# Output stores moved from the gpsimd queue to the sync queue, edge-scatter schedule shifted to the last eight tiles of layer 1, and the last tile's finish reordered with the range checks

A Trainium2 kernel in raw Bass, reviewed for correctness before it was run.

## The reference

~~~python
import numpy as np
import jax
import jax.numpy as jnp
def _softmax(x, axis=-1):
    return jax.nn.softmax(x, axis=axis)
def _gelu(x):
    return jax.nn.gelu(x, approximate=True)
def _silu(x):
    return jax.nn.silu(x)
def _sigmoid(x):
    return jax.nn.sigmoid(x)
def _layernorm(x, axis=-1, eps=1e-05):
    m = jnp.mean(x, axis=axis, keepdims=True)
    v = jnp.var(x, axis=axis, keepdims=True)
    return (x - m) / jnp.sqrt(v + eps)
def _scatter_add(tgt, idx, src, axis=0):
    return tgt.at[idx].add(src)
def _segment_sum(src, seg, n):
    return jax.ops.segment_sum(src, seg, n)
kernel_name = 'mk_gnn_resnorm_d2_gnn_r32_375d34'
def setup_inputs(seed: int=0):
    np.random.seed(seed)
    _w = jnp.asarray
    def _rec_inputs():
        import jax
        import jax.numpy as jnp
        _gk = jax.random.key(seed)
        x = -0.0003713 + 1 * jax.random.normal(jax.random.fold_in(_gk, 1), (3125, 256), jnp.float32)
        _s = jax.random.randint(jax.random.fold_in(_gk, 2), (25000,), 0, 3125, jnp.int32)
        _d = jax.random.randint(jax.random.fold_in(_gk, 3), (25000,), 0, 3125, jnp.int32)
        _loop = jnp.arange(3125, dtype=jnp.int32)
        src = jnp.concatenate([_s, _d, _loop])
        dst = jnp.concatenate([_d, _s, _loop])
        _o = jnp.argsort(dst, stable=True)
        src = src[_o]
        dst = dst[_o]
        edge_weight = -0.000423496 + 0.100023 * jax.random.normal(jax.random.fold_in(_gk, 12), (53125,), jnp.float32)
        return (x, src, dst, edge_weight)
    x, src, dst, edge_weight = _rec_inputs()
    def _L0_gnn_setup():
        import jax, jax.numpy as jnp
        import numpy as np
        N_NODES = 50000
        N_EDGES = 25000
        D = 256
        L = 3
        key = jax.random.key(seed)
        k1, k2, k3, k4, k5 = jax.random.split(key, 5)
        features = jax.random.normal(k1, (N_NODES, D), dtype=jnp.float32)
        scale = 1.0 / np.sqrt(D)
        W_self = jax.random.normal(k2, (L, D, D), dtype=jnp.float32) * scale
        W_neigh = jax.random.normal(k3, (L, D, D), dtype=jnp.float32) * scale
        bias = jnp.zeros((L, D), dtype=jnp.float32)
        src = jax.random.randint(k4, (N_EDGES,), 0, N_NODES, dtype=jnp.int32)
        dst = jax.random.randint(k5, (N_EDGES,), 0, N_NODES, dtype=jnp.int32)
        return {'features': features, 'W_self': W_self, 'W_neigh': W_neigh, 'bias': bias, 'src': src, 'dst': dst}
    _L0_gnn_all = _L0_gnn_setup()
    _L0_gnn_in = {k: v for k, v in _L0_gnn_all.items() if k in ('W_self', 'W_neigh', 'bias')}
    del _L0_gnn_all
    def _L1_gnn_setup():
        import jax, jax.numpy as jnp
        import numpy as np
        BLOCK_DIMS = [8] * 32
        def _mask_indices():
            d = sum(BLOCK_DIMS)
            mask = np.ones((d, d), dtype=np.int8)
            off = 0
            for b in BLOCK_DIMS:
                mask[off:off + b, off:off + b] = 0
                off += b
            rows, cols = np.nonzero(mask)
            return (d, rows.astype(np.int32), cols.astype(np.int32))
        key = jax.random.key(seed)
        k1, k2 = jax.random.split(key)
        d, rows, cols = _mask_indices()
        N = 15625
        X = jax.random.normal(k1, (N, d), dtype=jnp.float32)
        w_est = 0.1 * jax.random.normal(k2, (rows.shape[0],), dtype=jnp.float32)
        return {'X': X, 'w_est': w_est, 'rows': jnp.asarray(rows), 'cols': jnp.asarray(cols)}
    _L1_gnn_all = _L1_gnn_setup()
    _L1_gnn_in = {k: v for k, v in _L1_gnn_all.items() if k in ()}
    del _L1_gnn_all
    return {'x': x, 'src': src, 'dst': dst, 'edge_weight': edge_weight, 'L0_gnn_W_self': _L0_gnn_in['W_self'], 'L0_gnn_W_neigh': _L0_gnn_in['W_neigh'], 'L0_gnn_bias': _L0_gnn_in['bias']}
def reference(x, src, dst, edge_weight, L0_gnn_W_self, L0_gnn_W_neigh, L0_gnn_bias):
    import jax
    import jax.numpy as jnp
    def _L0_gnn_ref(features, W_self, W_neigh, bias, src, dst):
        import jax, jax.numpy as jnp
        import numpy as np
        N_NODES = 50000
        N_EDGES = 25000
        D = 256
        L = 3
        n = features.shape[0]
        ones = jnp.ones(src.shape[0], dtype=features.dtype)
        deg = jax.ops.segment_sum(ones, dst, num_segments=n)
        inv_deg = jnp.where(deg > 0, 1.0 / jnp.maximum(deg, 1.0), 0.0)[:, None]
        h = features
        for l in range(L):
            agg = jax.ops.segment_sum(h[src], dst, num_segments=n) * inv_deg
            h = h @ W_self[l] + agg @ W_neigh[l] + bias[l]
            if l < L - 1:
                h = jax.nn.relu(h)
        return h
    def _L1_gnn_ref(X, w_est, rows, cols):
        import jax, jax.numpy as jnp
        import numpy as np
        BLOCK_DIMS = [8] * 32
        def _mask_indices():
            d = sum(BLOCK_DIMS)
            mask = np.ones((d, d), dtype=np.int8)
            off = 0
            for b in BLOCK_DIMS:
                mask[off:off + b, off:off + b] = 0
                off += b
            rows, cols = np.nonzero(mask)
            return (d, rows.astype(np.int32), cols.astype(np.int32))
        d = X.shape[1]
        W = jnp.zeros((d, d), dtype=X.dtype).at[rows, cols].set(w_est)
        return X @ W
    x = _layernorm(x + _L0_gnn_ref(x, L0_gnn_W_self, L0_gnn_W_neigh, L0_gnn_bias, src, dst), axis=-1)
    x = _layernorm(x + _L1_gnn_ref(x, edge_weight, src, dst), axis=-1)
    return x
_drawn_inputs = setup_inputs
def setup_inputs(seed=0):
    import zlib
    import numpy as np
    out = dict(_drawn_inputs(seed))
    spreads = {'L0_gnn_bias': (0.0, 0.1)}
    factors = {}
    for name, (base, spread) in spreads.items():
        noise = np.random.default_rng([zlib.crc32(name.encode()), seed]).standard_normal(out[name].shape)
        drawn = base * np.exp(spread * noise) if base else spread * noise
        out[name] = jnp.asarray(drawn.astype(out[name].dtype))
    for name, factor in factors.items():
        out[name] = (out[name] * factor).astype(out[name].dtype)
    return out
~~~

## The kernel before

This version passed the check below.

Parts that the change does not touch are left out, as marked.

~~~python
from contextlib import ExitStack
import concourse.bass as bass
from concourse import mybir
ALU = mybir.AluOpType
ACT = mybir.ActivationFunctionType
AX = mybir.AxisListType
F32 = mybir.dt.float32
F16 = mybir.dt.float16
BF16 = mybir.dt.bfloat16
I32 = mybir.dt.int32
N = 3125
D = 256
E = 53125
LAYERS = 3
NP = 125
NT = N // NP
G5 = 5
NG = N // G5
GT = NG // NT
WIN = 128
ROWS = E // NP
KT = D // 128
LO = 2048.0
CHUNKS = (7, 6, 6, 6)
CW = max(CHUNKS)
STARTS = [sum(CHUNKS[:c]) for c in range(len(CHUNKS))]
BANKS = (4, 3, 3, 3, 3, 3, 3, 3)
BANK_STARTS = [sum(BANKS[:u]) for u in range(len(BANKS))]
NB_TILE = len(BANKS)
NB_ROW = G5 * NB_TILE
NC_ROW = G5 * len(CHUNKS)
BUILD_SUMS = 22
EARLY_BANKS = 4
GW = 56
GH = GW // 2
GS = 7
NL = 9
LW = 15 * NL
EPS = 1e-5
MAGIC = 12582912.0
HI_MAX = 60000.0
SLOTS = 3
WINDOWS_AT = 10
def before(v, period, slots):
    if v >= slots:
        return v - slots
    last = (period - 1) - ((period - 1 - v) % slots)
    return last - period
def after(engine, sem, count):
    if isinstance(count, int) and count <= 0:
        return
    engine.wait_ge(sem, count)
class Steps:
    def __init__(self, engine, sem):
        self.engine, self.sem, self.base, self.start, self.k = engine, sem, 0, 0, 0
# ... lines 56 to 68 left out
def build(nc, x, pairs, dst, heads, ew, w_self, w_neigh, bias, bias_cols, out, feat_t, g_feat, g_matrix):
    with ExitStack() as ctx:
        def sb(name, shape, dt):
            return ctx.enter_context(nc.sbuf_tensor(name, shape, dt))
        def ps(name, shape):
            return ctx.enter_context(nc.psum_tensor(name, shape, F32))
        def sem(name):
            return ctx.enter_context(nc.semaphore(name))
# ... lines 77 to 109 left out
        ramp_d = late[:, 768:768 + D]
        slot_no = early[0:GW, 2048:2048 + WIN]
        tmp, tmp_i = counts_mem[:, :].bitcast(F32), counts_mem[:, :].bitcast(I32)
        def area(base, k, n, view=tmp):
# ... lines 114 to 129 left out
        work = hot_mem[:, :].bitcast(F32)
        same = hot_mem[0:GW, 0:NL * WIN].rearrange("p (i n) -> p i n", n=WIN)
        win_k, last = hot_mem[0:GW, 1152:1152 + LW], hot_mem[0:GW, 1288:1288 + LW]
        win_v, win_q = work[0:GW, 712:712 + WIN], work[0:GW, 840:840 + WIN]
        factor = work[:, 712:712 + D].bitcast(BF16).rearrange("p (q f) -> p q f", q=2)
        turned = work[:, 968:968 + 3 * GW].rearrange("p (q g) -> p q g", q=3)
        hot_j = work[:, 1136:1136 + 5 * GW // 2].bitcast(BF16).rearrange("p (g j) -> p g j", j=5)
        parts = hot_mem[:, 2552:2552 + 15 * GW].bitcast(BF16).rearrange("p (q g j) -> p q g j", q=3, j=5)
        part = work[:, 1696:1696 + GW // 2].bitcast(BF16)
        rest_of = [rest[:, 0, :], rest[:, 1, :], work[0:NP, 1276:1276 + D]]
        ut_sb = work[:, 0:2 * D].rearrange("p (q k n) -> p q k n", q=2, k=KT)[:, :, :, 0:NP]
        res_sb = work[0:NP, 512:512 + 2 * D].rearrange("p (q f) -> p q f", q=2)
        agg = [ps(f"agg{q}", [128, 512]) for q in range(3)]
        own = [ps(f"own{q}", [128, 512]) for q in range(2)]
# ... lines 144 to 153 left out
        x_loaded = [sem(f"x_loaded{q}") for q in range(SLOTS)]
        out_stored = [sem(f"out_stored{q}") for q in range(2)]
        constants, pool_step = sem("constants"), sem("pool_step")
        rows_at, windows_at = sem("rows_at"), sem("windows_at")
# ... lines 158 to 171 left out
        own_read = sem("own_read")
        var2_ok, root2_ok, res_ok = sem("var2_ok"), sem("root2_ok"), sem("res_ok")
        x_tiles = x.rearrange("(r p b) f -> r p b f", r=G5, p=NP)
        out_tiles = out.rearrange("(r p b) f -> r p b f", r=G5, p=NP)
        self_w = w_self.rearrange("l (k p) n -> l p k n", p=128)
        neigh_w = w_neigh.rearrange("l (k p) n -> l p k n", p=128)
        def wide_slot(q):
            return feat_in[:, q, :] if q < SLOTS else feat_out[:, (2, 0)[q - SLOTS], :]
        def h_of(layer, b):
            return rest[:, 1, :] if layer == 2 and b % G5 == 4 else h_sb[:, b % G5 % 2, :]
        def halves(slot):
            return slot[:, 0:KT * NP].rearrange("p (k n) -> p k n", k=KT)
# ... lines 184 to 190 left out
        def loaded(n, j, b):
            if n % 2:
                return per_row[b % SLOTS] * (G5 * (n // 2) + j) + b // SLOTS + 1 + G5 * ((n + 1) // 2)
            return (per_row[b] * G5 * (n // 2) if b < SLOTS else 0) + G5 * ((n + 1) // 2) + j + 1
        def rows(engine, body):
            body(0)
# ... lines 197 to 226 left out
        def _(sp):
            sp.dma_start(heads_i, heads.rearrange("(a r) -> a r", a=1).broadcast_to([NP, ROWS])
                         ).then_inc(heads_in, 16)
            def load_x(j, b):
                after(sp, feat_read, G5 * j + b - G5 + 1)
                sp.dma_start(wide_slot(b)[0:NP, :], x_tiles[j, :, b, :]).then_inc(feat_loaded[b], 16)
            def store_x(j):
                for b in range(G5):
                    sp.wait_ge(xt_kept, G5 * j + b + 1)
                    sp.dma_start(feat_t[0, G5 * j + b], x_turned[:, b, :]).then_inc(x_turned_stored[b], 16)
                    if j + 1 < G5:
                        load_x(j + 1, b)
            load_x(0, 0)
            sp.dma_start(wn[:, :, :], neigh_w[0]).then_inc(wn_in, 16)
            for b in range(1, G5):
                load_x(0, b)
            sp.dma_start(bias_t[:, :, :], bias_cols).then_inc(bias_in, 16)
            sp.dma_start(ws[:, :, :], self_w[0]).then_inc(ws_in, 16)
            for j in range(G5):
                store_x(j)
            def store_h(layer, tile):
                q = tile % G5 % SLOTS
                sp.wait_ge(ht_kept, NT * layer + tile + 1)
                sp.dma_start(feat_t[layer + 1, tile], feat_out[:, q, 0:KT * NP]).then_inc(feat_stored[q], 16)
            def load_features(layer, n):
                def load(j):
                    if n == 1:
                        for q in range(G5 if j == 0 else 0):
                            sp.wait_ge(x_turned_stored[q], 16 * G5)
                    elif n % 2 == 0:
                        for q in range(SLOTS):
                            sp.wait_ge(feat_stored[q], 16 * per_row[q] * (G5 * (layer - 1) + j + 1))
                    for b in range(G5):
                        q, slot = b % SLOTS, feat_in[:, b % SLOTS, :]
                        if n % 2 == 0:
                            q, slot = b, wide_slot(b)
                            if j > 0:
                                sp.wait_ge(feat_read, NT * n + G5 * (j - 1) + b + 1)
                            elif b < SLOTS:
                                sp.wait_ge(feat_read, NT * n + before(b, G5, SLOTS) + 1)
                            else:
                                out_q = (2, 0)[b - SLOTS]
                                sp.wait_ge(feat_stored[out_q], 16 * per_row[out_q] * G5 * layer)
                        elif j == 0 and b < SLOTS:
                            sp.wait_ge(feat_read, NT * n - G5 + b + 1)
                        else:
                            sp.wait_ge(feat_read, NT * n + G5 * j + before(b, G5, SLOTS) + 1)
                        sp.dma_start(slot[:, 0:KT * NP], feat_t[layer, G5 * j + b]).then_inc(feat_loaded[q], 16)
                        if n % 2 and layer + 1 < LAYERS and G5 * j + b >= 4:
                            store_h(layer, G5 * j + b - 4)
                        if n % 2 == 0 and (j, b) in ((0, 2), (1, 1)):
                            store_h(layer - 1, NT - 2 + j)
                        if n == 5:
                            if j == 0 and b < SLOTS:
                                sp.wait_ge(feat_read, NT * n)
                                sp.wait_ge(feat_stored[b], 16 * per_row[b] * G5 * (LAYERS - 1))
                            after(sp, h_ok, 2 * NT + G5 * j + before(b, G5, SLOTS) + 1)
                            sp.dma_start(feat_out[0:NP, b % SLOTS, :], x_tiles[j, :, b, :]
                                         ).then_inc(x_loaded[b % SLOTS], 16)
                for j in range(G5):
                    load(j)
            for layer in range(LAYERS):
                if layer:
                    load_features(layer, 2 * layer)
                    sp.wait_ge(feat_read, 2 * NT * layer)
                    sp.dma_start(ws[:, :, :], self_w[layer]).then_inc(ws_in, 16)
                load_features(layer, 2 * layer + 1)
                if layer + 1 < LAYERS:
                    store_h(layer, NT - 4)
                    store_h(layer, NT - 3)
                    sp.wait_ge(feat_read if layer else msg_ok, NT * (2 * layer + 1))
                    sp.dma_start(wn[:, :, :], neigh_w[layer + 1]).then_inc(wn_in, 16)
        @block.gpsimd
        def _(pool):
            nc.gpsimd.memset(ident[:, :], 0.0).then_inc(pool_step, 1)
            nc.gpsimd.iota(thr_i, pattern=[[NG, 5]], base=0, channel_multiplier=G5).then_inc(constants, 1)
            nc.gpsimd.iota(ramp, pattern=[[1, NP], [0, CW]], base=0, channel_multiplier=0,
                           allow_small_or_imprecise_dtypes=True).then_inc(constants, 1)
            pool.wait_ge(pool_step, 1)
            nc.gpsimd.affine_select(out=ident[:, :], in_=ident[:, :], compare_op=ALU.not_equal, fill=1.0,
                                    base=0, pattern=[[-1, 128]], channel_multiplier=1).then_inc(constants, 1)
            nc.gpsimd.memset(squares[:, :], 0.0).then_inc(range_seen, 1)
            nc.gpsimd.memset(square[:, :], 0.0).then_inc(range_seen, 1)
            for t in range(5):
                pool.wait_ge(rows_at, t + 1)
                nc.gpsimd.indirect_dma_start(
                    out=found_i[:, t, :], out_offset=None, in_=dst[0:E].rearrange("(r n) -> r n", n=NP),
                    in_offset=bass.IndirectOffsetOnAxis(ap=row_i[:, t:t + 1], axis=0),
                    bounds_check=ROWS - 1, oob_is_err=False).then_inc(found_in[t], 16)
            for t in range(5):
                pool.wait_ge(windows_at, t + 1)
                nc.gpsimd.indirect_dma_start(
                    out=win_flat[:, t, :], out_offset=None, in_=pairs,
# ... lines 320 to 325 left out
            def see_tile(layer, j, b):
                at = 2 * (NT * layer + G5 * j + b)
                pool.wait_ge(hi_ok, NT * layer + G5 * j + b + 1)
                pool.wait_ge(range_seen, at + 2)
                tile = messages[:, G5 * j + b, 0:D]
                nc.gpsimd.tensor_tensor(square[:, :], tile, tile, ALU.mult).then_inc(range_seen, 1)
                pool.wait_ge(range_seen, at + 3)
                nc.gpsimd.tensor_tensor(squares[:, :], squares[:, :], square[:, :], ALU.add).then_inc(range_seen, 1)
            def see_range(layer):
                def row(j):
                    for b in range(G5):
                        see_tile(layer, j, b)
                rows(pool, row)
            nc.gpsimd.memset(lo_scale, LO).then_inc(pool_step, 1)
            pool.wait_ge(pool_step, 2)
            def low(j):
                for b in range(G5):
                    pool.wait_ge(rest_ok, G5 * j + b + 1)
                    nc.gpsimd.tensor_tensor(messages[:, G5 * j + b, D:2 * D], rest_all[:, G5 * j + b, :], lo_scale,
                                            ALU.mult).then_inc(lo_ok, 1)
            rows(pool, low)
            see_range(0)
            pool.wait_ge(hot_ok, NC_ROW * G5)
            nc.gpsimd.iota(slot_no, pattern=[[1, WIN]], base=1, channel_multiplier=0,
                           allow_small_or_imprecise_dtypes=True).then_inc(late_ok, 1)
            nc.gpsimd.iota(ramp_d, pattern=[[1, D]], base=0, channel_multiplier=0,
                           allow_small_or_imprecise_dtypes=True).then_inc(late_ok, 1)
            pool.dma_start(bias_row, bias[LAYERS - 1:LAYERS, :].broadcast_to([NP, D])).then_inc(bias_row_in, 16)
            see_range(1)
            pool.wait_ge(bias_row_in, 16)
            def store_out(j, b):
                j, b = (j - 1, b + G5) if b < 0 else (j, b)
                pool.wait_ge(res_ok, G5 * j + b + 1)
                pool.dma_start(out_tiles[j, :, b, :], res_sb[:, b % 2, :]).then_inc(out_stored[b % 2], 16)
            def add_bias(j):
                for b in range(G5):
                    q = b % SLOTS
                    pool.wait_ge(x_loaded[q], 16 * nth(0, j, b))
                    nc.gpsimd.tensor_tensor(feat_out[0:NP, q, :], feat_out[0:NP, q, :], bias_row,
                                            ALU.add).then_inc(xb_ok, 1)
                    if not (isinstance(j, int) and b < 2):
                        store_out(j, b - 2)
                    see_tile(2, j, b)
            rows(pool, add_bias)
            store_out(G5, -2)
            store_out(G5, -1)
            pool.wait_ge(out_stored[0], 16 * 15)
            pool.wait_ge(out_stored[1], 16 * 10)
            nc.gpsimd.memset(square[:, :], 0.0).then_inc(special_done, 1)
            def general_path():
                nc.gpsimd.iota(g_ramp, pattern=[[1, N]], base=0, channel_multiplier=0,
                               allow_small_or_imprecise_dtypes=True).then_inc(g_const, 1)
                nc.gpsimd.iota(g_part, pattern=[[0, 1]], base=0, channel_multiplier=1).then_inc(g_const, 1)
                nc.gpsimd.memset(g_zero, 0.0).then_inc(g_zeroed, 1)
                pool.wait_ge(g_zeroed, 1)
                nc.gpsimd.memset(g_rows[:, D:D + 1], 1.0).then_inc(g_const, 1)
                nc.gpsimd.memset(g_c[:, 31:32], 0.0).then_inc(g_carried, 1)
                with pool.Fori(0, ROWS) as r:
                    pool.wait_ge(g_w_in, r * 16 + 16)
                    pool.wait_ge(g_idx_ok, r + 1)
                    pool.wait_ge(g_carried, r + 1)
                    nc.gpsimd.tensor_tensor(g_c[:, 31:32], g_zero[:, 0:1], g_zero[:, 0:1], ALU.add
                                            ).then_inc(g_carried, 1)
                    nc.gpsimd.indirect_dma_start(
                        out=g_matrix, out_offset=bass.IndirectOffsetOnAxis(ap=g_idx[:, 0:1], axis=0),
                        in_=g_w, in_offset=None, bounds_check=D * D - 1, oob_is_err=False).then_inc(g_scat, 16)
                for layer in range(LAYERS):
                    with pool.Fori(0, ROWS) as r:
                        pool.wait_ge(g_got, r + (layer * ROWS + 1))
                        pool.wait_ge(g_carried, r + ((layer + 1) * ROWS + 1))
                        nc.gpsimd.tensor_tensor(g_c[:, 31:32], g_zero[:, 0:1], g_zero[:, 0:1], ALU.add
                                                ).then_inc(g_carried, 1)
                        nc.gpsimd.indirect_dma_start(
                            out=g_rows[:, 0:D], out_offset=None, in_=x if layer == 0 else g_feat[layer - 1],
                            in_offset=bass.IndirectOffsetOnAxis(ap=g_idx[:, 0:1], axis=0),
                            bounds_check=N - 1, oob_is_err=False).then_inc(g_hot_rows, 16)
            if_general(pool, general_path)
        @block.tensor
        def _(pe):
            pe.wait_ge(constants, 3)
            pe.wait_ge(wn_in, 16)
            def first_messages(j):
                def message(j, b):
                    j, b = (j - 1, b + G5) if b < 0 else (j, b)
                    pe.wait_ge(xt_kept, G5 * j + b + 1)
                    after(pe, rest_ok, G5 * j + b - G5 + 1)
# ... lines 412 to 415 left out
                for b in range(G5):
# ... lines 417 to 422 left out
                    ins.then_inc(feat_read, 1)
                    if not (isinstance(j, int) and b == 0):
                        message(j, b - 1)
                return message
# ... lines 427 to 464 left out
            def aggregate(layer):
# ... lines 466 to 474 left out
                def turn_edges():
                    pe.wait_ge(edges_ok, 1)
                    for q, window in enumerate((win_w, win_s, win_j)):
                        ins = nc.tensor.transpose(turn[1][:, q * GW:(q + 1) * GW], window[0:GW, :],
                                                  ident[0:GW, 0:GW])
                    ins.then_inc(edges_turned, 1)
                def scatter(g):
# ... lines 482 to 489 left out
                def row(j, build=False, edges=False, scattering=False):
                    for b in range(G5):
                        tile = NT * layer + G5 * j + b
                        lagged = not (isinstance(j, int) and j == 0 and b == 0)
                        read, base = (own_read, 0) if layer == 2 else (h_ok, NT * layer)
                        after(pe, read, base + G5 * j + before(b, G5, 3) + 1)
                        if build:
                            pe.wait_ge(kept, NB_ROW * (j + 1))
                        g = 0
                        for q in range(NT):
                            if not lagged and q in (0, 4):
                                pe.wait_ge(lo_ok, NT * (layer + 1) - (3 if q == 0 else 0))
                            ins = nc.tensor.matmul(agg[b % 3][0:NP, :], counts[:, G5 * q + b, bass.ds(j * NP, NP)],
                                                   messages[:, q, :], start=(q == 0), stop=(q == NT - 1))
                            if q == NT - 1:
                                ins.then_inc(agg_ok, 1)
                            if q == 6:
                                pe.wait_ge(feat_loaded[b % SLOTS], 16 * loaded(n, j, b))
                                after(pe, read, base + G5 * j + before(b, G5, 2) + 1)
                                for k in range(KT):
                                    ins = nc.tensor.matmul(own[b % 2][0:NP, 0:D], halves(feat_in[:, b % SLOTS, :])[:, k, :],
                                                           ws[:, k, :], start=(k == 0), stop=(k == KT - 1))
                                ins.then_inc(feat_read, 1)
                            if q == (18 if layer == 2 else 12) and lagged:
                                turn_h(layer, j, b - 1)
                            if q == 10 and layer == 2 and not (isinstance(j, int) and j == 0 and b < 2):
                                mix_h(j, b - 2)
                            if q == 23 and edges and b == 0:
                                turn_edges()
                            if scattering and q >= 10 and q % 2 == 0 and (q - 10) // 2 < GS and not (j == 3 and b == 0):
                                first = (G5 * (j - 3) + b - 1) * GS
                                if first < GW:
                                    scatter(first + (q - 10) // 2)
                            while build and g < GT and g * BUILD_SUMS < (q + 1) * GT:
                                count(j + 1, b, g)
                                g += 1
                pe.wait_ge(ws_in, 16 * (layer + 1))
                if layer == 0:
                    row(0, build=True)
                    with pe.Fori(1, G5 - 1) as j:
                        row(j, build=True)
                    pe.wait_ge(kept, NB_ROW * G5)
                    row(G5 - 1)
                elif layer == 1:
                    row(0)
                    with pe.Fori(1, 3) as j:
                        row(j)
                    row(3, edges=True, scattering=True)
                    row(4, scattering=True)
                else:
                    rows(pe, row)
                if layer == 2:
# ... lines 542 to 547 left out
            def messages_of(layer):
                n = 2 * layer
                pe.wait_ge(wn_in, 16 * (layer + 1))
                def row(j):
                    first = isinstance(j, int) and j == 0
                    for b in range(G5):
                        if first and b == 0:
                            pe.wait_ge(h_ok, NT * layer - 1)
                        if first and b == 3:
                            turn_h(layer - 1, G5, -1)
                        pe.wait_ge(feat_loaded[b], 16 * loaded(n, j, b))
# ... lines 559 to 570 left out
            def general_path():
# ... lines 572 to 577 left out
                for layer in range(LAYERS):
# ... lines 579 to 587 left out
                    with pe.Fori(0, NT) as t:
# ... lines 589 to 595 left out
                        ins.then_inc(g_turned, 1)
                        pe.wait_ge(g_kept, at if layer < 2 else t * 2 + (2 * NT + 1))
                        for q in range(4):
                            ins = nc.tensor.matmul(own[0][0:NP, 0:D], g_t[:, q, :], (ws, wn)[q // 2][:, q % 2, :],
# ... lines 600 to 614 left out
        def _(act):
# ... lines 616 to 619 left out
            def first_row(j):
                def hi(j, b):
                    j, b = (j - 1, b + G5) if b < 0 else (j, b)
                    act.wait_ge(msg_ok, G5 * j + b + 1)
                    hi_of(0, j, b)
                for b in range(G5):
# ... lines 626 to 629 left out
                    nc.scalar.activation(x_turned[:, b, :], turn[b % 2][:, 0:KT * NP],
                                         ACT.Copy).then_inc(xt_kept, 1)
                    if not (isinstance(j, int) and b == 0):
                        hi(j, b - 1)
                return hi
# ... lines 635 to 658 left out
            def keep_h(layer, j, b):
                j, b = (j - 1, b + G5) if b < 0 else (j, b)
                q, t = b % SLOTS, NT * layer + G5 * j + b
                act.wait_ge(h_turned, t + 1)
# ... lines 663 to 667 left out
            def keep_both(j):
                for b in range(G5):
                    if not (isinstance(j, int) and b == 0):
                        keep_counts(j + 1, b, range(EARLY_BANKS))
                        keep_h(0, j, b - 1)
# ... lines 673 to 721 left out
            def general_path():
# ... lines 723 to 734 left out
                for layer in range(LAYERS):
# ... lines 736 to 742 left out
                    with act.Fori(0, NT) as t:
                        act.dma_start(g_h, feat[bass.ds(t * NP, NP), :]).then_inc(g_tile_in, 16)
                        act.dma_start(g_x, x[bass.ds(t * NP, NP), :]).then_inc(g_tile_in, 16)
                        for q in range(2 if layer == 2 else 1):
                            act.wait_ge(g_turned, t + (NT * layer + 1) if layer < 2 else t * 2 + (2 * NT + 1 + q))
                            n = 4 if q == 0 else 2
                            nc.scalar.activation(g_t[:, 0:n, :],
# ... lines 750 to 761 left out
        def _(dve):
# ... lines 763 to 792 left out
            def split_rows(layer):
# ... lines 794 to 800 left out
                def row(j):
                    for b in range(G5):
# ... lines 803 to 805 left out
                        v.tensor_tensor(rest_of[b % 3], msg[b][0:NP, 0:D], messages[:, tile, 0:D],
                                        ALU.subtract).then_inc(rest_ok, 1)
                        if not (isinstance(j, int) and b == 0):
                            low(j, b - 1)
                rows(dve, row)
# ... lines 811 to 854 left out
            def make_hot(j, w, degrees=False):
# ... lines 856 to 863 left out
                ins.then_inc(hot_ok, 1)
                if degrees and w > 1 and w - 2 < 3 * G5:
                    degree_of(2 + (w - 2) // G5, (w - 2) % G5)
            for w in range(NC_ROW):
# ... lines 868 to 883 left out
            def row0(j, last=False):
                step.row(j, 2 * G5)
                for b in range(G5):
                    for w in range(4 * b + 2, 4 * b + 6):
                        if w < NC_ROW:
                            make_hot(j + 1, w)
                        elif not last:
                            make_hot(j + 2, w - NC_ROW)
                    make_h(0, j, b).then_inc(h_ok, 1)
# ... lines 893 to 904 left out
            step(v.memset(win_k, 0.0))
            step(v.tensor_scalar(win_v, win_j[0:GW, :], 0.0, None, ALU.is_ge))
            step(v.scalar_tensor_tensor(out=win_v, in0=win_s[0:GW, :], scalar=float(D), in1=win_v,
                                        op0=ALU.is_lt, op1=ALU.mult))
            step(v.scalar_tensor_tensor(out=win_q, in0=win_s[0:GW, :], scalar=5.0, in1=win_j[0:GW, :],
                                        op0=ALU.mult, op1=ALU.add))
            step(v.scalar_tensor_tensor(out=win_k[:, 0:WIN], in0=win_q, scalar=1.0, in1=win_v,
# ... lines 912 to 914 left out
            def last_use(i):
                mine = win_k[:, bass.ds(i, NL)].unsqueeze(2).broadcast_to([GW, NL, WIN])
                theirs = win_k[:, 0:WIN].unsqueeze(1).broadcast_to([GW, NL, WIN])
                step(v.tensor_tensor(same, mine, theirs, ALU.is_equal))
                step(v.tensor_tensor(same, same, slot_no.unsqueeze(1).broadcast_to([GW, NL, WIN]), ALU.mult))
                step(v.tensor_reduce(last[:, bass.ds(i, NL)], same, AX.X, ALU.max))
            def make_factor(g):
# ... lines 922 to 937 left out
            dve.wait_ge(win_w_in, 16)
            v.tensor_tensor(win_w[0:GW, :], win_w[0:GW, :], last[:, 0:WIN], ALU.mult).then_inc(edges_ok, 1)
            def join_parts(half):
                dve.wait_ge(scattered, GH * (half + 1))
                n = min(5 * GH, D - half * 5 * GH)
                for k, bank in enumerate((mix, turn[1])):
                    v.tensor_reduce(w1[:, k, bass.ds(half * 5 * GH, n)],
                                    bank[:, 0:3 * 5 * GH].rearrange("p (q c) -> p c q", q=3)[:, 0:n, :],
                                    AX.X, ALU.add).then_inc(w1_ok, 1)
            for t in range(3 * G5, NT):
                if t == 3 * G5 + 1:
                    dve.wait_ge(act_step, 1)
                    for j in range(5):
                        ins = v.tensor_scalar(hot_j[:, :, j], turned[:, 2, :], float(j), None, ALU.is_equal)
                    step(ins)
                    for q in range(3):
                        step(v.tensor_copy(part, turned[:, 0, :]))
                        step(v.tensor_tensor(parts[:, q], hot_j,
                                             part.unsqueeze(2).broadcast_to([128, GW, 5]), ALU.mult))
                        if q < 2:
                            step(v.tensor_tensor(turned[:, 0, :], turned[:, 0, :], part, ALU.subtract))
                first = (t - 3 * G5 - 1) * GS
                if first == GH:
                    join_parts(0)
                if 0 <= first < GW:
                    for g in range(first, first + GS):
                        make_factor(g)
                make_h(1, t // G5, t % G5).then_inc(h_ok, 1)
            join_parts(1)
            step.done()
            split_rows(2)
            def norm(value, at, t, var, root):
                step(v.bn_stats(small[:, at:at + 6], value))
                v.memset(small[:, 60:61], 0.0)
                v.bn_aggr(small[:, at + 6:at + 8], small[:, at:at + 6]).then_inc(var, 1)
                dve.wait_ge(root, t + 1)
                step(v.reciprocal(small[:, at + 9:at + 10], small[:, at + 8:at + 9]))
            def nth2(j, b):
                return (3, 2)[b % 2] * j + b // 2 + 1
            def finish(j, b):
                j, b = (j - 1, b + G5) if b < 0 else (j, b)
                t = G5 * j + b
                r = res_sb[:, b % 2, :]
                dve.wait_ge(mixed, t + 1)
                after(dve, out_stored[b % 2], 16 * (nth2(j, b) - 1))
                v.tensor_tensor(r, h_of(2, b), mix[0:NP, 0:D], ALU.add).then_inc(out_ok, 1)
                dve.wait_ge(out_ok, t + 1)
                norm(r, 12, t, var2_ok, root2_ok)
                v.tensor_scalar(r, r, small[:, 18:19], small[:, 21:22], ALU.subtract, ALU.mult).then_inc(res_ok, 1)
            def row2(j):
                step.row(j, 7 * G5)
                if not isinstance(j, int):
                    step.start = step.start - 2
                for b in range(G5):
                    t = G5 * j + b
                    make_h(2, j, b).then_inc(own_read, 1)
                    dve.wait_ge(own_read, t + 1)
                    z = h_of(2, b)
                    dve.wait_ge(xb_ok, t + 1)
                    step(v.tensor_tensor(z, z, feat_out[0:NP, b % SLOTS, :], ALU.add))
                    norm(z, 0, t, var_ok, root_ok)
                    v.tensor_scalar(z, z, small[:, 6:7], small[:, 9:10], ALU.subtract, ALU.mult).then_inc(h_ok, 1)
                    if not (isinstance(j, int) and b == 0):
                        finish(j, b - 1)
            row2(0)
            with dve.Fori(1, G5) as j:
                row2(j)
            step.base, step.k = step.base + 5 * 7 * G5 - 2, 0
            step.start = step.base
            dve.wait_ge(range_seen, 2 * NT * LAYERS + 2)
            step(v.tensor_reduce(small[:, 42:43], squares[:, :], AX.X, ALU.add))
            step(v.tensor_scalar(small[:, 42:43], small[:, 42:43], HI_MAX * HI_MAX, None, ALU.is_lt))
            step(v.scalar_tensor_tensor(out=small[:, 43:44], in0=small[:, 41:42], scalar=1.0,
                                        in1=small[:, 42:43], op0=ALU.add, op1=ALU.subtract))
            step(v.tensor_reduce(small[:, 44:45], degree[:, :], AX.X, ALU.add))
            v.memset(small[:, 45:46], 1.0).then_inc(checks_ok, 1)
            finish(G5, -1)
            dve.wait_ge(checked, 1)
            step(v.tensor_scalar(small[0:1, 46:47], turn[1][0:1, 1:2], float(E), None, ALU.not_equal))
            step(v.tensor_scalar(small[0:1, 47:48], turn[1][0:1, 0:1], 0.0, None, ALU.is_gt))
            step(v.tensor_tensor(small[0:1, 46:47], small[0:1, 46:47], small[0:1, 47:48], ALU.max))
            v.tensor_copy(general[0:1, 0:1], small[0:1, 46:47]).then_inc(general_ok, 1)
            def general_path():
                dve.wait_ge(g_const, 3)
                one = Steps(dve, g_step)
                one(v.tensor_copy(g_c[:, 0:1], g_part))
                one(v.tensor_scalar(g_later, g_ramp[:, 0:NP], g_c[:, 0:1], None, ALU.is_gt))
                one.done()
                per = 7
                with dve.Fori(0, ROWS) as r:
                    one.row(r, per)
                    dve.wait_ge(g_pair_in, r * 16 + 16)
                    one(v.tensor_copy(g_c[:, 1:3], g_pair))
                    one(v.tensor_scalar(g_c[:, 3:5], g_c[:, 1:3], float(D), None, ALU.is_lt))
                    one(v.tensor_tensor(g_c[:, 3:4], g_c[:, 3:4], g_c[:, 4:5], ALU.mult))
# ... lines 1033 to 1055 left out
                for layer in range(LAYERS):
# ... lines 1057 to 1071 left out
                    dve.wait_ge(g_added, (layer + 1) * ROWS * NT)
                    per = 3 if layer < 2 else 9
                    with dve.Fori(0, NT) as t:
                        one.row(t, per)
# ... lines 1076 to 1079 left out
                        v.tensor_scalar(g_mean, g_sum[:, t, 0:D], g_c[:, 3:4], None, ALU.mult).then_inc(g_mean_ok, 1)
                        dve.wait_ge(g_prod, at if layer < 2 else t * 2 + (2 * NT + 1))
                        one(v.tensor_tensor(g_st, own[0][0:NP, 0:D], g_bias[:, layer * D:(layer + 1) * D], ALU.add))
                        if layer < 2:
                            v.tensor_scalar(g_st, g_st, 0.0, None, ALU.max).then_inc(g_st_ok, 1)
                        else:
                            dve.wait_ge(g_tile_in, at * 32)
                            one(v.tensor_tensor(g_st, g_st, g_x, ALU.add))
# ... lines 1088 to 1099 left out
_OUT = (N, D)
def kernel(x, src, dst, edge_weight, L0_gnn_W_self, L0_gnn_W_neigh, L0_gnn_bias):
# ... lines 1102 to 1119 left out
    args = [nc.dram_tensor(k, v.shape, mybir.dt.from_np(v.dtype), kind="ExternalInput").ap()
            for k, v in arrays.items()]
    out = nc.dram_tensor("out", _OUT, F32, kind="ExternalOutput").ap()
    feat_t = nc.dram_tensor("feat_t", (LAYERS, NT, 128, KT * NP), F32, kind="Internal").ap()
    g_feat = [nc.dram_tensor(f"g_feat{q}", (N, D), F32, kind="Internal").ap() for q in range(LAYERS - 1)]
    g_matrix = nc.dram_tensor("g_matrix", (D * D, 1), F32, kind="Internal").ap()
# ... lines 1126 to 1128 left out
~~~

## The change

The change takes the output stores off the gpsimd queue, so that the bias adds and range checks no longer wait on finished tiles. The sync queue issues each store four tiles behind its loads. The edge scatter for the second matrix starts one tile later, giving the vector engine a whole tile to build its one-hot and split operands, and the edge transposes are issued earlier in tile 15. The vector engine finishes and releases the last output tile before it waits for the range totals.

~~~diff
--- before.py
+++ after.py
@@ -33,8 +33,9 @@
 EARLY_BANKS = 4
 GW = 56
 GH = GW // 2
 GS = 7
+SCATTER_FROM = NT - GW // GS
 NL = 9
 LW = 15 * NL
 EPS = 1e-5
 MAGIC = 12582912.0
@@ -247,8 +248,12 @@
             def store_h(layer, tile):
                 q = tile % G5 % SLOTS
                 sp.wait_ge(ht_kept, NT * layer + tile + 1)
                 sp.dma_start(feat_t[layer + 1, tile], feat_out[:, q, 0:KT * NP]).then_inc(feat_stored[q], 16)
+            def store_out(tile):
+                j, b = divmod(tile, G5)
+                sp.wait_ge(res_ok, tile + 1)
+                sp.dma_start(out_tiles[j, :, b, :], res_sb[:, b % 2, :]).then_inc(out_stored[b % 2], 16)
             def load_features(layer, n):
                 def load(j):
                     if n == 1:
                         for q in range(G5 if j == 0 else 0):
@@ -282,8 +287,10 @@
                                 sp.wait_ge(feat_stored[b], 16 * per_row[b] * G5 * (LAYERS - 1))
                             after(sp, h_ok, 2 * NT + G5 * j + before(b, G5, SLOTS) + 1)
                             sp.dma_start(feat_out[0:NP, b % SLOTS, :], x_tiles[j, :, b, :]
                                          ).then_inc(x_loaded[b % SLOTS], 16)
+                            if G5 * j + b >= 4:
+                                store_out(G5 * j + b - 4)
                 for j in range(G5):
                     load(j)
             for layer in range(LAYERS):
                 if layer:
@@ -295,8 +302,10 @@
                     store_h(layer, NT - 4)
                     store_h(layer, NT - 3)
                     sp.wait_ge(feat_read if layer else msg_ok, NT * (2 * layer + 1))
                     sp.dma_start(wn[:, :, :], neigh_w[layer + 1]).then_inc(wn_in, 16)
+            for tile in range(NT - 4, NT):
+                store_out(tile)
         @block.gpsimd
         def _(pool):
             nc.gpsimd.memset(ident[:, :], 0.0).then_inc(pool_step, 1)
             nc.gpsimd.iota(thr_i, pattern=[[NG, 5]], base=0, channel_multiplier=G5).then_inc(constants, 1)
@@ -352,24 +361,16 @@
                            allow_small_or_imprecise_dtypes=True).then_inc(late_ok, 1)
             pool.dma_start(bias_row, bias[LAYERS - 1:LAYERS, :].broadcast_to([NP, D])).then_inc(bias_row_in, 16)
             see_range(1)
             pool.wait_ge(bias_row_in, 16)
-            def store_out(j, b):
-                j, b = (j - 1, b + G5) if b < 0 else (j, b)
-                pool.wait_ge(res_ok, G5 * j + b + 1)
-                pool.dma_start(out_tiles[j, :, b, :], res_sb[:, b % 2, :]).then_inc(out_stored[b % 2], 16)
             def add_bias(j):
                 for b in range(G5):
                     q = b % SLOTS
                     pool.wait_ge(x_loaded[q], 16 * nth(0, j, b))
                     nc.gpsimd.tensor_tensor(feat_out[0:NP, q, :], feat_out[0:NP, q, :], bias_row,
                                             ALU.add).then_inc(xb_ok, 1)
-                    if not (isinstance(j, int) and b < 2):
-                        store_out(j, b - 2)
                     see_tile(2, j, b)
             rows(pool, add_bias)
-            store_out(G5, -2)
-            store_out(G5, -1)
             pool.wait_ge(out_stored[0], 16 * 15)
             pool.wait_ge(out_stored[1], 16 * 10)
             nc.gpsimd.memset(square[:, :], 0.0).then_inc(special_done, 1)
             def general_path():
@@ -513,13 +514,13 @@
                             if q == (18 if layer == 2 else 12) and lagged:
                                 turn_h(layer, j, b - 1)
                             if q == 10 and layer == 2 and not (isinstance(j, int) and j == 0 and b < 2):
                                 mix_h(j, b - 2)
-                            if q == 23 and edges and b == 0:
+                            if q == 16 and edges and b == 0:
                                 turn_edges()
-                            if scattering and q >= 10 and q % 2 == 0 and (q - 10) // 2 < GS and not (j == 3 and b == 0):
-                                first = (G5 * (j - 3) + b - 1) * GS
-                                if first < GW:
+                            if scattering and q >= 10 and q % 2 == 0 and (q - 10) // 2 < GS:
+                                first = (G5 * j + b - SCATTER_FROM) * GS
+                                if first >= 0:
                                     scatter(first + (q - 10) // 2)
                             while build and g < GT and g * BUILD_SUMS < (q + 1) * GT:
                                 count(j + 1, b, g)
                                 g += 1
@@ -955,9 +956,9 @@
                         step(v.tensor_tensor(parts[:, q], hot_j,
                                              part.unsqueeze(2).broadcast_to([128, GW, 5]), ALU.mult))
                         if q < 2:
                             step(v.tensor_tensor(turned[:, 0, :], turned[:, 0, :], part, ALU.subtract))
-                first = (t - 3 * G5 - 1) * GS
+                first = (t - SCATTER_FROM) * GS
                 if first == GH:
                     join_parts(0)
                 if 0 <= first < GW:
                     for g in range(first, first + GS):
@@ -1003,16 +1004,16 @@
             with dve.Fori(1, G5) as j:
                 row2(j)
             step.base, step.k = step.base + 5 * 7 * G5 - 2, 0
             step.start = step.base
+            finish(G5, -1)
             dve.wait_ge(range_seen, 2 * NT * LAYERS + 2)
             step(v.tensor_reduce(small[:, 42:43], squares[:, :], AX.X, ALU.add))
             step(v.tensor_scalar(small[:, 42:43], small[:, 42:43], HI_MAX * HI_MAX, None, ALU.is_lt))
             step(v.scalar_tensor_tensor(out=small[:, 43:44], in0=small[:, 41:42], scalar=1.0,
                                         in1=small[:, 42:43], op0=ALU.add, op1=ALU.subtract))
             step(v.tensor_reduce(small[:, 44:45], degree[:, :], AX.X, ALU.add))
             v.memset(small[:, 45:46], 1.0).then_inc(checks_ok, 1)
-            finish(G5, -1)
             dve.wait_ge(checked, 1)
             step(v.tensor_scalar(small[0:1, 46:47], turn[1][0:1, 1:2], float(E), None, ALU.not_equal))
             step(v.tensor_scalar(small[0:1, 47:48], turn[1][0:1, 0:1], 0.0, None, ALU.is_gt))
             step(v.tensor_tensor(small[0:1, 46:47], small[0:1, 46:47], small[0:1, 47:48], ALU.max))
~~~

## The check

The check is the build for the chip, then a run in the instruction-level simulator with its race detector on. The run must end, and the outputs must be finite and agree with the reference within bounds. The ways it can end:

A. it passes
B. a data race: two accesses to the same memory (SBUF, PSUM or DRAM) that nothing orders, a PSUM bank conflict among them
C. a semaphore race: a wait that different increments can meet, or an increment or clear that is not ordered with a wait and can change what the wait sees
D. deadlock or hang: instructions wait on each other for ever, whether the build finds the cycle, the simulator stops, or the run times out
E. NaN or inf turns up in an output or on the way
F. wrong values: finite, but they differ from the reference by more than the check allows
G. a read of memory that was never written or still holds another tile's data, or an access out of bounds
H. the build refuses the kernel: no space, an operand or instruction that the hardware rules do not allow, or a check of the builder such as low-precision accumulation
I. the chip stops the program with an error

## The review, before the run

**Store queue: can SP block itself?** This is the largest structural change. In `load_features(2, 5)` SP at tile t loads `feat_in` and x for t, then waits `res_ok >= t-3` to store tile t-4.
- DVE's `finish(t-4)` runs after z(t-3). It needs `xb_ok` for t-3 and `mixed` for t-4.
- PE issues `mix_h` for t-4 at q == 10 of tile t-2, so it needs `feat_loaded` only up to t-2. SP has already issued loads through t.
- `after(dve, out_stored[b % 2], ...)` waits for tile t-6, or for t-7 when b is 1. When b is 0 it waits for t-5, because b=4 and the next row's b=0 share `res_sb` slot 0. SP issued the store of t-5 in its tile t-1 step.
- First instance: tile 4 waits for `finish(0)`, which needs z(1) and PE tile 2. Both are available, so there is no cycle.

**Coverage and counts.** The loop stores tiles 0..20 (t = 4..24) and the tail stores 21..24. Slot 0 gets 3×5 = 15 stores and slot 1 gets 10, matching `16 * 15` and `16 * 10` in pool. DVE's last wait is nth2(4,4)-1 = 14 stores on slot 0, the last of them tile 22.

**Store semaphores.** On HWDGE part of the 16 can arrive early (the Trainium skill, "DMA: Bandwidth & Descriptors"), so two stores in flight on one semaphore would be unsafe where a wait counts only the first. `res_ok` for the next tile on a slot follows DVE's wait for the previous store, so only one is in flight.

**Ordering pool loses.** Pool no longer waits on `res_ok` per tile. Its add on `feat_out` is still gated by `x_loaded`. The x reload is gated by `h_ok`, which follows DVE's read. The final `out_stored` waits still precede `special_done`.

**Scatter shift.** `SCATTER_FROM` = 25 - 56//7 = 17.
- PE scatters 7 groups at q = 10..22 of tiles 17..24, so `first` runs 0..49 and all 56 groups are issued.
- Tiles 15 and 16 give -14 and -7 and are excluded by `first >= 0`. DVE uses the same formula with `0 <= first < GW`.
- `hot_j` and `parts` are still built at t = 16, before `make_factor(0)` at t = 17.
- `join_parts(0)` runs at t = 21 and needs 28 scatters, finished in PE tile 20. It still directly precedes `make_factor(28)`.
- `join_parts(1)` still follows `make_h(1, 24)` and waits for 56. PE issues the last scatter at q = 22 of tile 24, before that tile's `agg_ok`.
- Later DVE writes over `factor` and `parts` (`res_sb`, `rest_of[2]`) follow that wait.

**Bank `turn[1]`.** The old schedule scattered in tiles 16..23 and read the bank after tile 24, so `turn_h` for tile 23 could not have used it. The same holds with tile 24 added.

**Edge transposes at q == 16.** Between q 16 and q 23 of tile 15, PE has only aggregate matmuls: the lagged transpose is at 12 and the scatter is excluded. No wait or bank use changes sides. DVE raises `edges_ok` before `make_h(1, 15)`, so this wait cannot close a loop.

**Steps bookkeeping.** `finish(G5, -1)` now comes right after the base is reset. Its two steps in `norm` are counted wherever it stands. It uses `small` columns 12..21 and 60, while the checks use 41..47. `special_done` no longer implies that the checks have read `squares`, but the memset before it writes `square`, and `general_ok` still follows the checks.

**Least trusted place: the end of layer 2 on PE.** `finish(24)` waits for `mixed` 25 and now precedes `checks_ok`. If PE waited for `checks_ok` before `mix_h` of tile 24, the two engines would lock. Those PE lines are not shown. The check result is needed only after the finish, and putting it ahead of the last mix would have delayed the output in the old version too. The likely order is therefore both mixes first, then the check matmul.

**Numerics, shapes, build.** The same arithmetic runs on the same buffers. SP's loop over j and the scattering rows use Python integers, so `divmod` and `first` are static. The store is a plain fp32 copy, allowed on the sync queue.

Chances: A 80%, B 4%, C 2%, D 11%, E 0.5%, F 1%, G 0.5%, H 0.5%, I 0.5%.

Forecast: A

## The result

The version failed with a data race.

~~~text
RaceCondition: Single-core race (core 0)
WRITE(square) without proper synchronization with prior op READ(square) which is Pool instruction #226, but this WRITE is only synchronized with Pool instructions through #225.
Prior Instruction I-1268 :  PL TensorTensor wait:S[range_seen]>=R[Pool_tmp_1265] out=[dt.float32@squares_set:[[256, 125], [1, 256]]] in=[dt.float32@squares_set:[[256, 125], [1, 256]], dt.float32@square_set:[[256, 125], [1, 256]]] op=AluOpType.add  update:S[range_seen]++1
Current Instruction I-1273 :  PL Memset wait:S[out_stored1]>=160 out=[dt.float32@square_set:[[256, 125], [1, 256]]] mode=Const constant=0  update:S[special_done]++1
~~~

## The repair

A later version passed the same check. Against the failing version:

~~~diff
--- before.py
+++ after.py
@@ -364,18 +364,19 @@
             pool.wait_ge(bias_row_in, 16)
             def add_bias(j):
                 for b in range(G5):
                     q = b % SLOTS
                     pool.wait_ge(x_loaded[q], 16 * nth(0, j, b))
                     nc.gpsimd.tensor_tensor(feat_out[0:NP, q, :], feat_out[0:NP, q, :], bias_row,
                                             ALU.add).then_inc(xb_ok, 1)
                     see_tile(2, j, b)
             rows(pool, add_bias)
+            pool.wait_ge(range_seen, 2 * NT * LAYERS + 2)
             pool.wait_ge(out_stored[0], 16 * 15)
             pool.wait_ge(out_stored[1], 16 * 10)
             nc.gpsimd.memset(square[:, :], 0.0).then_inc(special_done, 1)
             def general_path():
                 nc.gpsimd.iota(g_ramp, pattern=[[1, N]], base=0, channel_multiplier=0,
                                allow_small_or_imprecise_dtypes=True).then_inc(g_const, 1)
                 nc.gpsimd.iota(g_part, pattern=[[0, 1]], base=0, channel_multiplier=1).then_inc(g_const, 1)
                 nc.gpsimd.memset(g_zero, 0.0).then_inc(g_zeroed, 1)
                 pool.wait_ge(g_zeroed, 1)
~~~

## Why

**The fault.** The last Pool read of `square` and the closing memset of `square` are no longer ordered by any wait. The read is the second half of `see_tile`:

`nc.gpsimd.tensor_tensor(squares[:, :], squares[:, :], square[:, :], ALU.add).then_inc(range_seen, 1)`

The write is

`nc.gpsimd.memset(square[:, :], 0.0).then_inc(special_done, 1)`

Both are on Pool, and the kernel does not rely on program order there. Inside `see_tile` it waits `range_seen` at `at + 2` before it overwrites `square`, and at `at + 3` before it reads it.

**The count.** Two memsets raise `range_seen` to 2, and each of the 75 tiles (NT × LAYERS = 25 × 3) adds 2, so the total is 152.
- For layer 2, j = 4, b = 4, `at` is 2 × 74 = 148.
- The multiply raises the semaphore to 151. The add waits for 151 and raises it to 152.
- Pool has therefore waited for the multiply but not for the add.

This fits the message: synchronisation reaches #225, and the unguarded read is #226.

**What ordered it before.** Pool's `store_out(G5, -1)` resolves to j = 4, b = 4 and waited `res_ok >= 25`. DVE raises that count in `finish(G5, -1)`. In the old code `finish(G5, -1)` stood after `dve.wait_ge(range_seen, 2 * NT * LAYERS + 2)`, which is 152. So `res_ok` 25 implied that the last add had completed. The order was real, but it came about through DVE.

**What removed it.** The change puts `finish(G5, -1)` ahead of that DVE wait. Tile 24 of the output can now be finished and stored with `range_seen` at 151 or less. The memset waits only on `out_stored[0]` and `out_stored[1]`. Those trace back through SP's `res_ok` wait to a DVE `finish` that needs `xb_ok` for tile 24. That is the bias add, which Pool issues before the multiply and the add. No path reaches 152.

**Which half of the change did it.** By the code, moving the stores to SP would not have broken the order alone. Tile 24 is stored on `out_stored[0]`, the memset waits for all 15 of its stores, and SP waits `res_ok` 25 first. With `finish` left in its old place that chain still passes through 152 (not run). With the stores kept on Pool and only `finish` moved, no wait ahead of the memset would reach 152 either (not run).

**The repair.** One line does everything:

`pool.wait_ge(range_seen, 2 * NT * LAYERS + 2)`

Pool now waits for its own add before the memset. This is a true ordering edge, and the same threshold DVE had supplied. It cures the missing order and does not merely hide it from the check. It cannot block, since all 152 increments are Pool instructions issued earlier.

The store queue, `SCATTER_FROM`, the transposes at `q == 16` and the early `finish` are all unchanged in the version that passed, so none of them needed undoing.

**Not settled.** The failing run stopped at the race. Whether its output values would have been right was not shown.

## On a chip

Probably only the checker objects: the Trainium skill's GPSIMD Engine Reference says each Q7 core starts the next instruction once it has finished its share of the current one, and names as the hazard partitions that a different core wrote. The tool message shows both accesses to `square` with the same 125-partition pattern, so each core would overwrite only what it had itself read; no chip run is shown.

## The review in hindsight

The review reached the right memset and one implication lost by the same move, then closed the matter with the wrong buffer: "`special_done` no longer implies that the checks have read `squares`, but the memset before it writes `square`". It looked only for DVE's read of `squares`. It did not ask who last read `square`, which is Pool's own add in `see_tile`, called a few lines above the memset.

The paragraph "Ordering pool loses" followed only `feat_out` and noted that "The final `out_stored` waits still precede `special_done`", without tracing what those waits imply about `range_seen`. Apart from the sentence quoted above, "Steps bookkeeping" treated the moved `finish(G5, -1)` as a matter of step counts and `small` columns.

The printed code was enough. The paired waits at `at + 2` and `at + 3` show that same-engine accesses to `square` need a semaphore, and in the printed code the final total of 152 is awaited only by DVE, now after the last `finish`. The place named as least trusted, PE at the end of layer 2, was not the fault, and B was given 4%.

## What to carry to other kernels

When an instruction is moved across a wait, list what every later waiter on its semaphore used to learn through that wait, including waiters on the engine that raised the awaited count. For each write that closes a phase, find the last reader of those exact bytes on each engine, the writer's own included, and the wait that covers that reader's increment. A wait for the next-to-last count, here 151 of 152, leaves the last instruction uncovered. Where the order matters, a direct wait on the reader's own semaphore survives rescheduling better than a chain through another engine.
